# A change to a kernel

A Trainium2 kernel in raw Bass. Each change is traced through the code before it is run; then its result is given, and at the end why.

## The inputs

From the reference program:

~~~python
kernel_name = 'mk_vit_tower_cls_d1_tok_img1024_r4_6bd7bc'
~~~

The reference program's inputs, by name, type and shape:

~~~text
x: float32 [8, 5, 128, 128]
cls_tok: float32 [1, 1, 256]
L0_tok_W: float32 [320, 256]
L0_tok_gamma: float32 [256]
L0_attn_w_qkv: float32 [768, 256]
L0_attn_w_out: float32 [256, 256]
L0_attn_b_out: float32 [256]
L0_ffn_gamma: float32 [256]
L0_ffn_beta: float32 [256]
L0_ffn_router_w: float32 [8, 256]
L0_ffn_W1: float32 [8, 256, 1024]
L0_ffn_W2: float32 [8, 1024, 256]
~~~

## The kernel

This version passes the check below. Parts that the changes do not touch are left out, as marked.

~~~python
from contextlib import ExitStack
import concourse.bass as bass
import numpy as np
from concourse import mybir
F32 = mybir.dt.float32
BF16 = mybir.dt.bfloat16
I32 = mybir.dt.int32
ALU = mybir.AluOpType
ACT = mybir.ActivationFunctionType
AX = mybir.AxisListType
P = 128
B, C, IMG = 8, 5, 128
PATCH = 8
GRID = IMG // PATCH
D = 256
NTOK = GRID * GRID + 1
ROWS = B * NTOK
HEADS, HD = 16, 16
E, F = 8, 1024
KC = D // P
# ... lines 21 to 23 left out
TT = NTOK + 1
OC = (TT + 31) // 32 * 32
KT = TT // 3
BANK = 512
TILES = GRID
# ... lines 29 to 42 left out
def shape_tables():
# ... lines 44 to 59 left out
    valid[B:, 16] = 0
# ... lines 61 to 68 left out
class Steps:
    def __init__(self, eng, sem, apart=None):
        self.eng, self.sem, self.n, self.turn, self.apart = eng, sem, 0, 0, apart
    def done(self, ins, apart=None):
        ins.then_inc(self.sem, 1)
        self.n += 1
        wait(self.eng, self.sem, self.turn + self.n, apart or self.apart)
# ... lines 76 to 80 left out
def wait(eng, sem, value, apart=None):
    if not isinstance(value, int) or value > 0:
        eng.wait_ge(sem, value)
        if apart is not None and not isinstance(value, int):
            eng.sem_inc(apart, 1)
def vit_block(nc, x, cls_tok, tok_w, tok_gamma, w_qkv, w_out, b_out, f_gamma, f_beta, router_w, w1, w2,
# ... lines 87 to 99 left out
        def add(self, name, shape, dt=F32):
            t = at(name, shape, dt, self.end)
            self.end += size(shape, dt)
            return t
    with ctx:
        keep = Region(base[0])
        h_tok = keep.add("h_tok", [P, 17, D])
# ... lines 107 to 111 left out
        gam_t = keep.add("gam_t", [P, D])
        bout = keep.add("bout", [P, D])
        gam_f = keep.add("gam_f", [P, D])
        bet_f = keep.add("bet_f", [P, D])
        r_t = keep.add("r_t", [P, KC, E])
        bst = [keep.add(f"bst{n}", [P, 4, 6]) for n in range(2)]
        mv = [keep.add(f"mv{n}", [P, 4, 2]) for n in range(2)]
        rs = [keep.add(f"rs{n}", [P, 4]) for n in range(2)]
        nb = [keep.add(f"nb{n}", [P, 4]) for n in range(2)]
        mhalf = keep.add("mhalf", [P, 2])
        wo_t = keep.add("wo_t", [P, 4, D])
        lwt = keep.add("lwt", [P, SLOTS])
        gid = keep.add("gid", [P, SLOTS], I32)
        sid = keep.add("sid", [P, SLOTS], I32)
        eid = keep.add("eid", [1, SLOTS], I32)
        lgt = keep.add("lgt", [P, 17, E])
        unused = keep.add("unused", [P, 1])
        g_idx = keep.add("g_idx", [P, 2, 1], I32)
        s_idx = keep.add("s_idx", [P, 2, 1], I32)
        ph = Region(keep.end)
        pt = ph.add("pt", [P, 8, 3 * TT])
        wqkv_t = ph.add("wqkv_t", [P, KC, 3 * D])
# ... lines 134 to 140 stand in the diff
        assert st.end <= ph.end
        at_start = ph.end
        ao = Region(at_start)
        attn_t = ao.add("attn_t", [P, 4, B * TT])
        su = Region(at_start)
        wq_raw = su.add("wq_raw", [P, 6, D])
        wo_in = su.add("wo_in", [P, KC, D])
        wo_raw = su.add("wo_raw", [P, KC, 4, 4, 32])
        r_raw = su.add("r_raw", [E, D])
        tri_f = su.add("tri_f", [P, P])
        wt = su.add("wt", [FT, 3, D])
        xs = su.add("xs", [P, 2, NFEAT])
        xt = su.add("xt", [FT, 2, 3, P])
        zs = su.add("zs", [P, 2, D])
        assert su.end <= ao.end
        ro = Region(st.end)
# ... lines 157 to 181 left out
        assert ro2.end <= st.end
        fx = Region(keep.end)
        xg = fx.add("xg", [P, 2, D])
# ... lines 185 to 187 left out
        yb = fx.add("yb", [P, 2, D])
# ... lines 189 to 192 left out
        w2_sb = wr.add("w2_sb", [P, E, F // P, D])
# ... lines 194 to 199 left out
        zt = ov.add("zt", [P, KC, B * TT])
# ... lines 201 to 220 left out
        s_ps = ctx.enter_context(nc.psum_tensor("s_ps", [P, 2 * BANK], F32))
        st_ps = [ctx.enter_context(nc.psum_tensor(f"st_ps{i}", [P, 2 * BANK], F32)) for i in range(2)]
        o_ps = ctx.enter_context(nc.psum_tensor("o_ps", [P, BANK], F32))
        m_ps = ctx.enter_context(nc.psum_tensor("m_ps", [P, BANK], F32))
        bank = [s_ps[:, 0:BANK], s_ps[:, BANK:], st_ps[0][:, 0:BANK], st_ps[0][:, BANK:],
                st_ps[1][:, 0:BANK], st_ps[1][:, BANK:], o_ps[:, :], m_ps[:, :]]
        split_rows = nc.dram_tensor("split_rows", [3, 4, P, TT], BF16).ap()
        xn_rows = nc.dram_tensor("xn_rows", [ROWS, D], F32).ap()
        acc_rows = nc.dram_tensor("acc_rows", [ROWS + P, D], F32).ap()
        def sem(name):
            return ctx.enter_context(nc.semaphore(name))
        sp_passed, pool_passed, dve_passed = sem("sp_passed"), sem("pool_passed"), sem("dve_passed")
# ... lines 233 to 262 left out
        oa_ready, op_ready, h1_ready, u_ready, xa_ready, xg_done = (
            sem("oa_ready"), sem("op_ready"), sem("h1_ready"), sem("u_ready"), sem("xa_ready"), sem("xg_done"))
        bn3_done, bn4_done = sem("bn3_done"), sem("bn4_done")
        stats3, stats4, rstd3, rstd4 = sem("stats3"), sem("stats4"), sem("rstd3"), sem("rstd4")
        base_ready, xn_ready, xn_turned, xnt_ready, lg_ready, lg_read = (
            sem("base_ready"), sem("xn_ready"), sem("xn_turned"), sem("xnt_ready"), sem("lg_ready"), sem("lg_read"))
        xn_out, acc_out = [sem("xn_out0"), sem("xn_out1")], sem("acc_out")
# ... lines 270 to 283 left out
        at_b = attn_t[:, :, :].rearrange("p g (b t) -> p g b t", t=TT)
        at_grid = at_b[:, :, :, 1:NTOK].rearrange("p g b (h w) -> p g b h w", w=GRID)
# ... lines 286 to 311 left out
        PASSES = (B - 4) // 2
        def all_turns(eng, body, step=None, per=0):
# ... lines 314 to 322 left out
            body(B - 3, 1, "loop")
            body(B - 2, 0, "short")
            body(B - 1, 1, "last")
# ... lines 326 to 328 left out
        def all_steps(eng, body, step=None, per=0):
            for s in range(STEP0):
                body(s, s % 2)
            with eng.Fori(0, STEP_PASSES, 1) as i:
                if step is not None:
                    step.enter(i, 2 * per)
                body(2 * i + STEP0, STEP0 % 2)
                body(2 * i + (STEP0 + 1), (STEP0 + 1) % 2)
                if step is not None:
                    step.leave(STEP_PASSES)
            for s in range(STEP0 + 2 * STEP_PASSES, 12):
                body(s, s % 2)
        def some(w, count=TILES):
            return not isinstance(w, int) or 0 <= w < count
        def rows(w):
            return B if isinstance(w, int) and w == TILES else P
        def pair_end(pair):
            return min(2 * pair + 2, TILES + 1) if isinstance(pair, int) else 2 * pair + 2
# ... lines 347 to 359 left out
        def _(sp):
            for b in range(B):
# ... lines 362 to 371 left out
            def store_split(bb):
                wait(sp, rot_done, 4 * (bb + 1), apart=sp_passed)
                wait(sp, stack_in, 16 * LOADS * bb)
                sp.dma_start(split_rows.rearrange("r c p t -> p r c t"), parts[:, :, :, :]).then_inc(split_out, 16)
            def load_stack(bb, par, cold):
                wait(sp, split_out, 16 * (bb + 1), apart=sp_passed)
# ... lines 378 to 404 left out
            sp.wait_ge(norm_done, PRE + 4 * B)
            sp.wait_ge(proj_ready, 4 * B)
# ... lines 407 to 410 left out
            sp.wait_ge(oa_ready, TILES + 1)
# ... lines 412 to 414 left out
            acc_b = acc_rows[0:TILES * P].rearrange("(w b h) d -> b h w d", w=GRID, b=B)
            for b in range(B):
                sp.dma_start(out[b, 1:NTOK, :].rearrange("(h w) d -> h w d", w=GRID), acc_b[b]).then_inc(out_done, 16)
            sp.dma_start(out[:, 0, :], acc_rows[TILES * P:ROWS, :]).then_inc(out_done, 16)
            sp.wait_ge(out_done, 16 * (B + 1))
        @block.gpsimd
        def _(pool):
            step = Steps(pool, pool_step, apart=pool_passed)
# ... lines 423 to 427 left out
            def rstd(n, pair, q, ready, shift):
                p, m = (B, 1) if isinstance(pair, int) and pair == TILES // 2 else (P, 2)
                sl = slice(2 * q, 2 * q + m)
                step.done(pool.tensor_scalar(rs[n][0:p, sl], mv[n][0:p, sl, 1], EPS, None, ALU.add))
                last = pool.tensor_tensor(out=rs[n][0:p, sl], in0=rs[n][0:p, sl], in1=mhalf[0:p, 0:m], op=ALU.pow)
                if shift:
                    step.done(last)
                    step.done(pool.tensor_scalar(nb[n][0:p, sl], mv[n][0:p, sl, 0], -1.0, None, ALU.mult))
                    last = pool.tensor_tensor(out=nb[n][0:p, sl], in0=nb[n][0:p, sl], in1=rs[n][0:p, sl], op=ALU.mult)
                last.then_inc(ready, 1)
                wait(pool, ready, pair + 1, apart=pool_passed)
            def tokens_step(s, q):
                if some(s - 2, 9):
                    wait(pool, stats2, s - 1, apart=pool_passed)
                    if isinstance(s, int):
                        wait(pool, z_ready, 2 * (s - 2) - 2)
                    rstd(1, s - 2, q, rstd2, True)
                for k in range(2):
                    w = 2 * s + k - 2
                    if some(w):
                        wait(pool, normed, w + 1, apart=pool_passed)
                        pool.tensor_tensor(out=h_tok[:, w, :], in0=h_tok[:, w, :], in1=gam_t[:, :],
                                           op=ALU.mult).then_inc(gamma_done, 1)
                        wait(pool, gamma_done, w + 1, apart=pool_passed)
                if some(s, 8):
                    wait(pool, stats1, s + 1, apart=pool_passed)
                    rstd(0, s, q, rstd1, False)
            all_steps(pool, tokens_step, step, 4)
            def turn_rot(bb, c):
                wait(pool, rot_in, 4 * bb + c + 1)
                s = c
                step.done(pool.tensor_tensor(out=rot2[:, s, :], in0=rot2[:, s, :], in1=sin[:, :], op=ALU.mult))
                pool.tensor_tensor(out=rot1[:, s, :], in0=rot1[:, s, :], in1=rot2[:, s, :],
                                   op=ALU.add).then_inc(x_ready, 1)
            def rest1(bb, c):
# ... lines 463 to 465 left out
                pool.tensor_tensor(out=rot2[:, s, :], in0=rot1[:, s, :], in1=parts[:, 0, c, :],
                                   op=ALU.subtract).then_inc(r_ready, 1)
            def rest2(bb, c):
                wait(pool, p2_ready, 4 * bb + c + 1)
                s = c
                pool.tensor_tensor(out=parts[:, 2, c, :], in0=rot2[:, s, :], in1=parts[:, 1, c, :],
                                   op=ALU.subtract).then_inc(rot_done, 1)
            def max_parts(bb, g):
                s = g % 2
                wait(pool, s_read, HEADS * bb + 4 * g + 4, apart=pool_passed)
                wait(pool, mt_ready, 4 * bb + g - 1, apart=pool_passed)
                step.done(pool.tensor_scalar(mneg[:, s, :, :], mx[:, s, :, :], -1.0, None, ALU.mult))
                step.done(pool.tensor_copy(mpt[:, s, :, 0, :], mneg[:, s, :, :]))
                step.done(pool.tensor_tensor(out=mres[:, :, :], in0=mneg[:, s, :, :], in1=mpt[:, s, :, 0, :], op=ALU.subtract))
                step.done(pool.tensor_copy(mpt[:, s, :, 1, :], mres[:, :, :]))
                pool.tensor_tensor(out=mpt[:, s, :, 2, :], in0=mres[:, :, :], in1=mpt[:, s, :, 1, :],
                                   op=ALU.subtract).then_inc(mp_ready, 1)
# ... lines 483 to 490 left out
                        rest1(b + 2, c)
                        if c < 3:
                            rest2(b + 2, c)
                if kind != "last":
                    max_parts(b + 1, 1)
                if mids:
                    rest2(b + 2, 3)
            pool.wait_ge(small_in, 16 * SMALL_DMAS)
            pool.tensor_scalar(vv[0:KT, :, 2, :, HD:32], vv[0:KT, :, 2, :, HD:32], tab[0:KT, T_VM:T_VM + 1], None,
                               ALU.mult).then_inc(init_done, 1)
            for bb in range(2):
                for c in range(4):
                    rest1(bb, c)
                    rest2(bb, c)
            all_turns(pool, turn, step, PER_TURN)
            def norms_step(s, q):
# ... lines 507 to 516 stand in the diff
                        p = rows(w)
                        wait(pool, u_ready, w + 1, apart=pool_passed)
# ... lines 519 to 525 stand in the diff
                for n in (1, 2):
                    pool.tensor_tensor(out=vals[:, half, 3 + n, :], in0=vals[:, half, 2, :],
                                       in1=wpart[:, n, half].unsqueeze(2).to_broadcast([P, 17, SLOTS]),
                                       op=ALU.mult).then_inc(wv_ready, 1)
            pool.wait_ge(gid_ready, 1)
            pool.wait_ge(xn_out[0], 16 * 10)
            pool.wait_ge(xn_out[1], 16 * 9)
            pool.wait_ge(acc_out, 16 * 3)
            def gather(t, par):
                wait(pool, x_turned, t - 1)
                wait(pool, xg_in[par], 8 * (t - par), apart=pool_passed)
                step.done(pool.tensor_copy(g_idx[:, par, :], gid[:, bass.ds(t, 1)]))
                pool.indirect_dma_start(xg[:, par, :], None, xn_rows[:, :],
                                        bass.IndirectOffsetOnAxis(g_idx[:, par, :], 0)).then_inc(xg_in[par], 16)
            def scatter(t, par):
                wait(pool, y_added, 16 * t, apart=pool_passed)
                step.done(pool.tensor_copy(s_idx[:, par, :], sid[:, bass.ds(t, 1)]))
                wait(pool, y_ready, t + 1, apart=pool_passed)
# ... lines 544 to 560 left out
        def _(act):
            act.dma_start(eye[:, :], eye_in).then_inc(tok_in, 16)
            act.dma_start(gam_t[:, :], tok_gamma.unsqueeze(0).to_broadcast([P, D])).then_inc(tok_in, 16)
            act.dma_start(h_tok[0:B, 16, :], cls_tok[0].to_broadcast([B, D])).then_inc(tok_in, 16)
# ... lines 565 to 572 left out
            for dst, src in ((bout, b_out), (gam_f, f_gamma), (bet_f, f_beta)):
                act.dma_start(dst[:, :], src.unsqueeze(0).to_broadcast([P, D])).then_inc(small_in, 16)
            def copy_x(w, par):
                wait(act, tok_turned, w - 1)
                act.activation(xs[:, par, :].rearrange("p (r q) -> p r q", q=PATCH), xin[:, :, w, :],
                               ACT.Copy).then_inc(xs_ready, 1)
            def copy_h(w, par):
                wait(act, tok_proj, w + 1)
                act.activation(h_tok[:, w, :], bank[2 + par][:, 0:D], ACT.Copy).then_inc(h_raw, 1)
            def copy_zt(w, par):
                wait(act, z_turned, w + 1)
                if rows(w) == B:
                    src = bank[4 + par][:, 0:KC * B].rearrange("p (k b) -> p k b", k=KC)
                    act.activation(zt_b[:, :, :, 0], src, ACT.Copy).then_inc(zt_written, 1)
                    return
                src = bank[4 + par][:, 0:D].rearrange("p (k b h) -> p k b h", k=KC, b=B)
                for k in range(KC):
                    last = act.activation(zt_grid[:, k, :, :, w], src[:, k, :, :], ACT.Copy)
                last.then_inc(zt_written, 1)
            def make_z(w, k, q):
                p, slot = rows(w), 2 * q + k
                act.activation(zs[0:p, k, :], h_tok[0:p, w, :], ACT.Identity, bias=nb[1][0:p, slot:slot + 1],
                               scale=rs[1][0:p, slot:slot + 1]).then_inc(z_ready, 1)
            def tokens_step(s, q):
                if some(s - 3, 9):
                    wait(act, rstd2, s - 2)
                for k in range(2):
                    if some(2 * s + k - 6, TILES + 1):
                        make_z(2 * s + k - 6, k, 1 - q)
                for k in range(2):
                    w = 2 * s + k
                    if some(w + 2):
                        copy_x(w + 2, k)
                    if some(w):
                        copy_h(w, k)
                for k in range(2):
                    if some(2 * s + k - 6, TILES + 1):
# ... lines 610 to 612 left out
            all_steps(act, tokens_step)
            def part1(bb, c):
# ... lines 615 to 617 left out
                act.activation(parts[:, 0, c, :], rot1[:, c, :], ACT.Copy).then_inc(p1_ready, 1)
            def part2(bb, c):
                wait(act, r_ready, 4 * bb + c + 1)
                act.activation(parts[:, 1, c, :], rot2[:, c, :], ACT.Copy).then_inc(p2_ready, 1)
            def copy_z(bb):
                wait(act, v_ready, 3 * bb)
                act.activation(zb[:, :, :], zt_b[:, :, bb, :], ACT.Copy).then_inc(zb_ready, 1)
            def copy_v(bb, par, t):
# ... lines 626 to 628 left out
                src = m_ps[0:KT, 0:D].rearrange("p (h i) -> p h i", i=HD)
                scale = tab[0:KT, T_VM:T_VM + 1] if t == 2 else 1.0
                act.activation(dst, src, ACT.Copy, scale=scale).then_inc(v_written, 1)
            def copy_mt(bb, g):
                wait(act, mt_ready, 4 * bb + g + 1)
                act.activation(mtb[:, g % 2, :], m_ps[0:12, :].bitcast(BF16)[:, 0:TT], ACT.Copy).then_inc(mt_copied, 1)
            def copy_ob(bb, g):
                wait(act, ob_ready, 4 * bb + g + 1)
                act.activation(at_b[:, g, bb, :], ob[:, 0:TT], ACT.Copy).then_inc(norm_done, 1)
# ... lines 638 to 661 left out
                        if j == 13:
                            copy_mt(b + 1, 0)
                    if kind in ("first", "loop") and j == 15:
                        copy_z(b + 2)
            act.wait_ge(init_done, INIT)
            act.wait_ge(zt_done, 1)
            act.wait_ge(pt_cleared, 1)
            act.sem_inc(exp_done, PRE)
            copy_z(0)
            for bb in range(2):
                for c in range(4):
                    part1(bb, c)
                    part2(bb, c)
                if bb == 0:
                    for t in range(3):
                        copy_v(0, 0, t)
# ... lines 678 to 690 stand in the diff
                return act.activation(dst, src, ACT.Identity, bias=nb[n][0:p, slot:slot + 1],
# ... lines 692 to 717 stand in the diff
            act.wait_ge(norm_done, PRE + 4 * B)
# ... lines 719 to 724 stand in the diff
            act.dma_start(acc_rows[TILES * P:ROWS, :], h_tok[0:B, TILES, :]).then_inc(acc_out, 16)
            act.dma_start(acc_rows[ROWS:ROWS + P, :], h_tok[:, 0, :]).then_inc(acc_out, 16)
            act.wait_ge(ro_d, 1)
            act.activation(prob[:, :, :], tmp8[:, :, :], ACT.Exp, scale=1.0 / TEMP).then_inc(ex_ready, 1)
            act.activation(unused[:, :], tab[:, 0:1], ACT.Silu)
            def copy_xgt(t, par):
                wait(act, x_turned, t + 1)
                act.activation(xgt[:, par, :, :], bank[4][:, 0:D].rearrange("p (k q) -> p k q", k=KC),
                               ACT.Copy).then_inc(xgt_ready, 1)
            def silu(t, par):
                wait(act, g2_ready, t - 1)
                for half in range(2):
                    wait(act, g1_ready, 2 * t + half + 1)
                    act.activation(ht[:, par, half * 4:half * 4 + 4, :],
                                   bank[2 * par + half].rearrange("p (c q) -> p c q", c=4), ACT.Silu).then_inc(silu_done, 1)
            act.wait_ge(list_ready, 1)
# ... lines 741 to 746 left out
        def _(dve):
# ... lines 748 to 750 left out
            def setup_qkv():
                dve.wait_ge(raw_in, 16 * RAW_DMAS)
                for n in range(3):
                    dve.wait_ge(setup_ready, n + 1)
                    dve.tensor_copy(wqkv_t[:, :, 2 * n * P:(2 * n + 2) * P].rearrange("p k (o q) -> p o k q", o=2),
                                    bank[6 + n % 2].rearrange("p (o k q) -> p o k q", o=2, k=KC)).then_inc(setup_read, 1)
            def setup_out():
# ... lines 758 to 761 left out
                for n in range(2):
                    dve.wait_ge(setup_ready, n + 4)
                    dve.tensor_copy(wo_t[:, 2 * n:2 * n + 2, :].rearrange("p g d -> p (g d)"),
                                    bank[n]).then_inc(setup_read, 1)
                dve.wait_ge(setup_ready, 6)
                dve.tensor_copy(r_t[:, :, :], bank[0][:, 0:KC * E].rearrange("p (k e) -> p k e", k=KC)).then_inc(setup_read, 1)
            dve.wait_ge(tok_in, 16 * TOK_DMAS)
            dve.tensor_copy(eyeb[:, :], eye[:, :]).then_inc(raw_ready, 1)
            def copy_xt(w, par):
                wait(dve, tok_turned, w + 1)
                wait(dve, tok_proj, w - 1)
                dve.tensor_copy(xt[:, par, :, :], bank[par][0:FT, 0:3 * P].rearrange("p (c q) -> p c q", c=3)).then_inc(xt_ready, 1)
            def moments(n, pair, q, bn_done, ready):
                wait(dve, bn_done, pair_end(pair), apart=dve_passed)
                for k in range(2):
                    if some(2 * pair + k, TILES + 1):
                        p = rows(2 * pair + k)
                        last = dve.bn_aggr(mv[n][0:p, 2 * q + k, :], bst[n][0:p, 2 * q + k, :])
                last.then_inc(ready, 1)
            def tokens_step(s, q):
                if some(2 * s + 1):
                    copy_xt(2 * s + 1, 1)
                for k in range(2):
                    w = 2 * s + k - 4
                    if some(w, TILES + 1):
                        p = rows(w)
                        wait(dve, gamma_done, w + 1 if p == P else TILES, apart=dve_passed)
                        if p == B:
                            wait(dve, rstd2, s - 3)
                        dve.bn_stats(bst[1][0:p, 2 * q + k, :], h_tok[0:p, w, :]).then_inc(bn2_done, 1)
                if some(s - 2, 9):
                    moments(1, s - 2, q, bn2_done, stats2)
                for k in range(2):
                    w, slot = 2 * s + k - 2, 2 * (1 - q) + k
                    if some(w):
                        wait(dve, rstd1, s)
                        dve.tensor_scalar(h_tok[:, w, :], h_tok[:, w, :], mv[0][:, slot, 0:1], rs[0][:, slot:slot + 1],
                                          ALU.subtract, ALU.mult).then_inc(normed, 1)
                for k in range(2):
                    w = 2 * s + k
                    if some(w):
                        wait(dve, h_raw, w + 1, apart=dve_passed)
                        dve.bn_stats(bst[0][:, 2 * q + k, :], h_tok[:, w, :]).then_inc(bn1_done, 1)
                        if k == 0 and some(w + 2):
                            copy_xt(w + 2, 0)
                if some(s, 8):
                    moments(0, s, q, bn1_done, stats1)
# ... lines 809 to 811 left out
            all_steps(dve, tokens_step)
            dve.wait_ge(xs_ready, TILES)
            dve.memset(qs[SPLIT:P, :, :, :], 0.0).then_inc(qs_cleared, 1)
            dve.wait_ge(zt_written, TILES + 1)
# ... lines 816 to 818 left out
            def rotate(bb, c):
                wait(dve, proj_ready, 4 * bb + c + 1)
                wait(dve, rot_done, 4 * (bb - 1) + c + 1, apart=dve_passed)
                dve.stream_shuffle(rot2[:, c, :], m_ps[:, 0:TT], ROTATE)
                dve.tensor_tensor(out=rot1[:, c, :], in0=m_ps[:, 0:TT], in1=cos[:, :], op=ALU.mult).then_inc(rot_in, 1)
# ... lines 824 to 831 left out
            def normal(bb, g, stage):
# ... lines 833 to 838 left out
                elif stage == 2:
                    step.done(dve.tensor_tensor(out=oq_b[:, :, 0:HD], in0=ot_b[:, :, 0:HD],
                                                in1=rec[:, :].unsqueeze(2).to_broadcast([P, OC // 32, HD]),
                                                op=ALU.mult))
# ... lines 843 to 863 left out
            dve.memset(o_ps[:, D:OC], 1.0).then_inc(o_cleared, 1)
# ... lines 865 to 867 left out
            for bb in range(2):
                for i in range(6):
                    n = 4 * bb + i
                    if i < 4:
                        src = bank[FIRST_BANKS[bb][i]][:, 0:TT]
# ... lines 873 to 875 left out
                        dve.tensor_tensor(out=rot1[:, i, :], in0=src, in1=cos[:, :], op=ALU.mult).then_inc(rot_in, 1)
                    if 1 <= i < 5:
                        dve.wait_ge(turned0, n)
                        dve.tensor_tensor(out=rot2[:, i - 1, :], in0=rot2[:, i - 1, :], in1=sin[:, :],
                                          op=ALU.mult).then_inc(sined0, 1)
                    if i >= 2:
                        dve.wait_ge(sined0, n - 1)
                        dve.wait_ge(rot_in, n - 1)
                        dve.tensor_tensor(out=rot1[:, i - 2, :], in0=rot1[:, i - 2, :], in1=rot2[:, i - 2, :],
                                          op=ALU.add).then_inc(x_ready, 1)
            dve.tensor_tensor(out=h_tok[:, 0:TILES, :], in0=h_tok[:, 0:TILES, :],
                              in1=bout[:, :].unsqueeze(1).to_broadcast([P, TILES, D]),
                              op=ALU.add).then_inc(bias_added, 1)
            dve.tensor_tensor(out=h_tok[0:B, 16, :], in0=h_tok[0:B, 16, :], in1=bout[0:B, :],
                              op=ALU.add).then_inc(bias_added, 1)
            setup_out()
            all_turns(dve, turn, step, 8)
            for g in (2, 3):
                for stage in range(4):
                    normal(B - 1, g, stage)
            def norms_step(s, q):
                for k in range(2):
                    w = 2 * s + k
                    if some(w, TILES + 1):
                        p = rows(w)
                        wait(dve, op_ready, w + 1)
                        dve.tensor_tensor(out=h_tok[0:p, w, :], in0=bank[k][0:p, 0:D], in1=h_tok[0:p, w, :],
                                          op=ALU.add).then_inc(h1_ready, 1)
# ... lines 904 to 917 stand in the diff
                    w, slot = 2 * s + k - 2, 2 * (1 - q) + k
                    if some(w, TILES + 1):
                        p = rows(w)
                        wait(dve, u_ready, w + 1, apart=dve_passed)
# ... lines 922 to 934 stand in the diff
                        p = rows(w)
                        wait(dve, lg_ready, w + 1)
                        dve.tensor_copy(lgt[0:p, w, :], bank[4 + k][0:p, 0:E]).then_inc(lg_read, 1)
            dve.sem_inc(lg_read, PRE)
            dve.wait_ge(bias_added, 2)
            all_steps(dve, norms_step)
            def b17(ap):
                return ap.unsqueeze(2).to_broadcast([P, 17, E])
            desc = tab[:, T_DESC:T_DESC + E].unsqueeze(1).to_broadcast([P, 17, E])
            dve.wait_ge(lg_read, PRE + TILES + 1)
            step.done(dve.tensor_reduce(out=col[0][:, :], in_=lgt[:, :, :], op=ALU.max, axis=AX.X))
            dve.tensor_tensor(out=tmp8[:, :, :], in0=lgt[:, :, :], in1=b17(col[0][:, :]), op=ALU.subtract).then_inc(ro_d, 1)
            dve.wait_ge(ex_ready, 1)
            step.done(dve.tensor_reduce(out=col[0][:, :], in_=prob[:, :, :], op=ALU.add, axis=AX.X))
            step.done(dve.reciprocal(col[1][:, :], col[0][:, :]))
            step.done(dve.tensor_tensor(out=prob[:, :, :], in0=prob[:, :, :], in1=b17(col[1][:, :]), op=ALU.mult))
            for k in range(2):
                step.done(dve.tensor_reduce(out=topw[:, k, :], in_=prob[:, :, :], op=ALU.max, axis=AX.X))
                step.done(dve.tensor_tensor(out=tmp8[:, :, :], in0=prob[:, :, :], in1=b17(topw[:, k, :]), op=ALU.is_equal))
                step.done(dve.tensor_tensor(out=tmp8[:, :, :], in0=tmp8[:, :, :], in1=desc, op=ALU.mult))
                step.done(dve.tensor_reduce(out=col[0][:, :], in_=tmp8[:, :, :], op=ALU.max, axis=AX.X))
                step.done(dve.tensor_tensor(out=sel[k][:, :, :], in0=desc, in1=b17(col[0][:, :]), op=ALU.is_equal))
                if k == 0:
                    step.done(dve.scalar_tensor_tensor(out=prob[:, :, :], in0=sel[0][:, :, :], scalar=-4.0,
                                                       in1=prob[:, :, :], op0=ALU.mult, op1=ALU.add))
            step.done(dve.tensor_tensor(out=tmp8[:, :, :], in0=sel[0][:, :, :], in1=sel[1][:, :, :], op=ALU.add))
            dve.tensor_tensor(out=mask[:, :, :], in0=tmp8[:, :, :], in1=b17(tab[:, T_VALID:T_VALID + 17]),
                              op=ALU.mult).then_inc(mask_ready, 1)
            tw = topw[:, :, :].rearrange("p k t -> p (k t)")
            step.done(dve.tensor_copy(wpart[:, 0, :], tw))
            step.done(dve.tensor_tensor(out=wres[:, :], in0=tw, in1=wpart[:, 0, :], op=ALU.subtract))
            step.done(dve.tensor_copy(wpart[:, 1, :], wres[:, :]))
            step.done(dve.tensor_tensor(out=wpart[:, 2, :], in0=wres[:, :], in1=wpart[:, 1, :], op=ALU.subtract))
            dve.wait_ge(rank_ready, 2)
            step.done(dve.tensor_copy(tot[:, :, :], bank[1][:, 0:17 * E].rearrange("p (t e) -> p e t", e=E)))
            step.done(dve.tensor_tensor_scan(cum[:, :, :].rearrange("p e t -> p (e t)"), tab[:, T_RESET:T_END],
                                             tot[:, :, :].rearrange("p e t -> p (e t)"), 0.0, ALU.mult, ALU.add))
            step.done(dve.tensor_tensor(out=tot[:, :, :], in0=cum[:, :, :], in1=tot[:, :, :], op=ALU.subtract))
# ... lines 973 to 975 left out
            step.done(dve.tensor_tensor_scan(ntl[:, 1, :], tab[:, T_VALID:T_VALID + E], ntl[:, 0, :], 0.0, ALU.mult, ALU.add))
            step.done(dve.tensor_tensor(out=ntl[:, 2, :], in0=ntl[:, 1, :], in1=ntl[:, 0, :], op=ALU.subtract))
            step.done(dve.tensor_scalar(ntl[:, 2, :], ntl[:, 2, :], float(P), None, ALU.mult))
            step.done(dve.tensor_tensor(out=posn[:, :, :], in0=bank[0][:, 0:17 * E].rearrange("p (t e) -> p t e", e=E),
# ... lines 980 to 982 left out
            for k in range(2):
                step.done(dve.tensor_tensor(out=tmp8[:, :, :], in0=posn[:, :, :], in1=sel[k][:, :, :], op=ALU.mult))
# ... lines 985 to 993 left out
            dve.wait_ge(xn_out[0], 16 * 10)
            dve.wait_ge(xn_out[1], 16 * 9)
            for k in range(2):
# ... lines 997 to 1001 left out
                for n, src in ((0, tab[:, T_IDHI:T_IDHI + 17]), (1, tab[:, T_IDLO:T_IDLO + 17]), (3, wpart[:, 0, half])):
                    dve.tensor_tensor(out=vals[:, half, n, :], in0=vals[:, half, 2, :], in1=b17n(src, SLOTS), op=ALU.mult)
# ... lines 1004 to 1011 left out
            step.done(dve.tensor_copy(lst[:, :, :], bank[2][:, 0:6 * SLOTS].rearrange("p (v s) -> p v s", v=6)))
            step.done(dve.scalar_tensor_tensor(out=lst[:, 0, :], in0=lst[:, 0, :], scalar=float(P), in1=lst[:, 1, :],
                                               op0=ALU.mult, op1=ALU.add))
# ... lines 1015 to 1017 left out
            step.done(dve.tensor_scalar(lst[:, 2, :], lst[:, 2, :], -1.0, 1.0, ALU.mult, ALU.add))
            step.done(dve.scalar_tensor_tensor(out=lst[:, 0, :], in0=lst[:, 2, :], scalar=tab[:, T_DUMMY:T_DUMMY + 1],
                                               in1=lst[:, 0, :], op0=ALU.mult, op1=ALU.add))
# ... lines 1021 to 1026 left out
            def scale_y(t, par):
                wait(dve, g2_ready, t + 1)
                wait(dve, y_added, 16 * (t - 1))
                dve.tensor_scalar(yb[:, par, :], bank[5 + par][:, 0:D], lwt[:, bass.ds(t, 1)], None, ALU.mult).then_inc(y_ready, 1)
# ... lines 1031 to 1039 left out
        def _(pe):
            def mm(out_, lhs, rhs, start, stop):
                return pe.matmul(out_, lhs, rhs, start=start, stop=stop)
            def setup_qkv():
                pe.wait_ge(raw_in, 16 * RAW_DMAS)
                for n in range(3):
                    wait(pe, setup_read, n - 1)
                    for a in range(2):
                        for k in range(KC):
                            c0 = (2 * a + k) * P
                            last = pe.transpose(bank[6 + n % 2][:, c0:c0 + P], wq_raw[:, 2 * n + a, k * P:(k + 1) * P], eye[:, :])
                    last.then_inc(setup_ready, 1)
            def setup_out():
                pe.wait_ge(raw_ready, 3)
                for n in range(2):
                    for a in range(2):
                        for o in range(KC):
                            c0 = (2 * a + o) * P
                            last = pe.transpose(bank[n][:, c0:c0 + P],
# ... lines 1059 to 1061 left out
                for k in range(KC):
                    last = pe.transpose(bank[0][:, k * E:(k + 1) * E], r_raw[:, k * P:(k + 1) * P], eye[0:E, 0:E])
                last.then_inc(setup_ready, 1)
                pe.wait_ge(setup_read, 6)
            def turn_x(w, par):
                wait(pe, xs_ready, w + 1)
                wait(pe, xt_ready, w - 1)
                for c in range(3):
                    last = pe.transpose(bank[par][0:FT, c * P:(c + 1) * P], xs[:, par, CUT[c]:CUT[c] + FT], eye[:, :])
                last.then_inc(tok_turned, 1)
            def project(w, par):
                wait(pe, xt_ready, w + 1)
                wait(pe, h_raw, w - 1)
                for c in range(3):
                    last = mm(bank[2 + par][:, 0:D], xt[:, par, c, :], wt[:, c, :], c == 0, c == 2)
                last.then_inc(tok_proj, 1)
            def turn_z(w, par, p=P):
                wait(pe, z_ready, w + 1)
                for k in range(KC):
                    last = pe.transpose(bank[4 + par][:, k * p:(k + 1) * p], zs[0:p, par, k * P:(k + 1) * P], eye[0:p, 0:p])
                last.then_inc(z_turned, 1)
            def tokens_step(s, q):
                for k in range(2):
                    w = 2 * s + k
                    if some(w + 1):
                        turn_x(w + 1, 1 - k)
                    if some(w):
                        project(w, k)
                    if some(w - 6, TILES + 1):
                        turn_z(w - 6, k, rows(w - 6))
# ... lines 1092 to 1095 left out
            all_steps(pe, tokens_step)
            def wide(ps, lhs, rhs):
                for t in range(3):
                    l = lhs(t)
                    if t == 1:
                        a = BANK - TT
                        mm(ps[0:KT, TT:BANK], l, rhs[:, 0:a], True, True)
                        mm(ps[0:KT, BANK:2 * TT], l, rhs[:, a:TT], True, True)
                    else:
                        last = mm(ps[0:KT, t * TT:(t + 1) * TT], l, rhs, True, True)
# ... lines 1106 to 1117 left out
            def weigh(bb, par, g, t):
# ... lines 1119 to 1123 left out
                for j in range(4):
                    h = 4 * g + j
                    last = mm(o_ps[32 * j:32 * j + 32, 0:TT], vv[:, par, t, h, :],
# ... lines 1127 to 1129 left out
            def misc(use, prev):
# ... lines 1131 to 1133 left out
                if what == "p":
                    for k in range(KC):
                        last = mm(m_ps[:, 0:TT], wqkv_t[:, k, n_ * P:(n_ + 1) * P], zt_b[:, k, bb, :], k == 0, k == KC - 1)
                    last.then_inc(proj_ready, 1)
                elif what == "v":
                    wait(pe, zb_ready, bb + 1)
                    for k in range(KC):
                        last = mm(m_ps[0:KT, 0:D], zb[:, k, n_ * KT:(n_ + 1) * KT], wqkv_t[:, k, 2 * D:3 * D], k == 0, k == KC - 1)
# ... lines 1142 to 1168 left out
            pe.wait_ge(o_cleared, 1)
            for bb in range(2):
                for c in range(4):
                    for k in range(KC):
                        last = mm(bank[FIRST_BANKS[bb][c]][:, 0:TT], wqkv_t[:, k, c * P:(c + 1) * P], zt_b[:, k, bb, :],
                                  k == 0, k == KC - 1)
                    last.then_inc(proj_ready, 1)
            prev = (0, "p", 1, 3)
            for t in range(3):
                use = (0, "v", 0, t)
                misc(use, prev)
                prev = use
            setup_out()
            pe.wait_ge(init_done, INIT)
            pe.wait_ge(qs_cleared, 1)
            pe.sem_inc(pv_done, PRE)
# ... lines 1185 to 1195 stand in the diff
                for k in range(KC):
                    last = pe.transpose(bank[2 + par][:, k * p:(k + 1) * p], xn[0:p, slot, k * P:(k + 1) * P], eye[0:p, 0:p])
                last.then_inc(xn_turned, 1)
            def logits(w, par, p=P):
                wait(pe, xnt_ready, w + 1)
                wait(pe, lg_read, PRE + w - 1)
                for k in range(KC):
                    last = mm(bank[4 + par][0:p, 0:E], xnt[:, par, k, 0:p], r_t[:, k, :], k == 0, k == KC - 1)
                last.then_inc(lg_ready, 1)
            def norms_step(s, q):
                for k in range(2):
                    w = 2 * s + k
# ... lines 1208 to 1214 stand in the diff
            pe.wait_ge(norm_done, PRE + 4 * B)
            all_steps(pe, norms_step)
            pe.wait_ge(mask_ready, 1)
            flat = mask[:, :, :].rearrange("p t e -> p (t e)")
            mm(bank[0][:, 0:17 * E], trib[:, :], flat, True, True).then_inc(rank_ready, 1)
            mm(bank[1][:, 0:17 * E], onesb[:, :], flat, True, True).then_inc(rank_ready, 1)
            for c in range(34):
                if c % 17 == 0:
                    pe.wait_ge(oh_ready, c // 17 + 1)
                    pe.wait_ge(wv_ready, 2 * (c // 17 + 1))
                last = mm(bank[2][:, 0:6 * SLOTS], ohp[:, c, :], vals[:, c, :, :].rearrange("p v s -> p (v s)"), c == 0, c == 33)
            last.then_inc(list_ready, 1)
            def turn_g(t, par):
                wait(pe, xg_in[par], 8 * (t - par) + 16)
                wait(pe, xgt_ready, t)
                for k in range(KC):
                    last = pe.transpose(bank[4][:, k * P:(k + 1) * P], xg[:, par, k * P:(k + 1) * P], eye[:, :])
                last.then_inc(x_turned, 1)
            def gemm1(t, par):
                wait(pe, xgt_ready, t + 1)
                wait(pe, w1_ready, KC * (t + 1))
                for half in range(2):
                    wait(pe, silu_done, 2 * t - 3 + half)
                    for c in range(4):
                        for k in range(KC):
                            f0 = (half * 4 + c) * P
                            last = mm(bank[2 * par + half][:, c * P:(c + 1) * P], w1c[:, par, k, f0:f0 + P],
                                      xgt[:, par, k, :], k == 0, k == KC - 1)
                    last.then_inc(g1_ready, 1)
            def gemm2(t, par, e):
                wait(pe, y_ready, t - 1)
                for c in range(F // P):
                    if c % 4 == 0:
                        wait(pe, silu_done, 2 * t + c // 4 + 1)
                    last = mm(bank[5 + par][:, 0:D], ht[:, par, c, :], w2_sb[:, e, c, :], c == 0, c == F // P - 1)
# ... lines 1250 to 1267 left out
def kernel(x, cls_tok, L0_tok_W, L0_tok_gamma, L0_attn_w_qkv, L0_attn_w_out, L0_attn_b_out, L0_ffn_gamma,
# ... lines 1269 to 1278 left out
    args["out"] = nc.dram_tensor("out", (B, NTOK, D), F32, kind="ExternalOutput").ap()
# ... lines 1280 to 1282 left out
~~~

## The check

Each version is built for the chip and then run in the instruction-level simulator with its race detector on. The run must end, and the outputs must be finite and agree with the reference within bounds. A version can fail by a data race, a semaphore race, a deadlock, NaN or inf, wrong values, a read of memory that it has not written, or a refusal by the build. The simulator fills memory that was never written with NaN and refuses most reads of bytes that still belong to an earlier tile.

## Change 1, to the kernel above

~~~diff
--- before.py
+++ after.py
@@ -134,7 +134,7 @@
         cos = ph.add("cos", [P, TT])
         sin = ph.add("sin", [P, TT])
         st = Region(keep.end)
-        oa = st.add("oa", [P, 2, 4, P])
+        oa = st.add("oa", [P, 4, 4, P])
         xnt = st.add("xnt", [P, 2, KC, P])
         xn = st.add("xn", [P, 4, D])
         ut = st.add("ut", [P, 4, D])
@@ -507,10 +507,6 @@
                 if some(s, 9):
                     wait(pool, stats3, s + 1, apart=pool_passed)
                     rstd(0, s, q, rstd3, True)
-                if some(s - 1, 9):
-                    wait(pool, stats4, s, apart=pool_passed)
-                    wait(pool, xa_ready, 2 * (s - 1) - 2, apart=pool_passed)
-                    rstd(1, s - 1, 1 - q, rstd4, True)
                 for k in range(2):
                     w = 2 * s + k - 2
                     if some(w, TILES + 1):
@@ -519,7 +515,10 @@
                         pool.tensor_tensor(out=h_tok[0:p, w, :], in0=h_tok[0:p, w, :], in1=ut[0:p, 2 * (1 - q) + k, :],
                                            op=ALU.add).then_inc(base_ready, 1)
                         wait(pool, base_ready, w + 1, apart=pool_passed)
-            all_steps(pool, norms_step, step, 6)
+                if some(s - 1, 9):
+                    wait(pool, stats4, s, apart=pool_passed)
+                    rstd(1, s - 1, 1 - q, rstd4, False)
+            all_steps(pool, norms_step, step, 4)
             for k in range(2):
                 half = slice(17 * k, 17 * k + 17)
                 pool.wait_ge(wp_ready, k + 1)
@@ -678,13 +677,13 @@
             all_turns(act, turn)
             copy_ob(B - 1, 2)
             copy_ob(B - 1, 3)
-            def copy_oa(w, par):
-                wait(act, op_ready, w - 1)
+            def copy_oa(w, slot):
+                wait(act, op_ready, w - 3)
                 if rows(w) == B:
-                    act.activation(oa[:, par, :, 0:B], at_b[:, :, :, 0], ACT.Copy).then_inc(oa_ready, 1)
+                    act.activation(oa[:, slot, :, 0:B], at_b[:, :, :, 0], ACT.Copy).then_inc(oa_ready, 1)
                 else:
                     for g in range(4):
-                        last = act.activation(oa[:, par, g, :].rearrange("p (b h) -> p b h", b=B),
+                        last = act.activation(oa[:, slot, g, :].rearrange("p (b h) -> p b h", b=B),
                                               at_grid[:, g, :, :, w], ACT.Copy)
                     last.then_inc(oa_ready, 1)
             def norm(dst, src, n, slot, p):
@@ -692,26 +691,20 @@
                                       scale=rs[n][0:p, slot:slot + 1])
             def norms_step(s, q):
                 for k in range(2):
-                    if some(2 * s + k + 1, TILES + 1):
-                        copy_oa(2 * s + k + 1, 1 - k)
-                for k in range(2):
                     w = 2 * s + k - 2
                     if some(w, TILES + 1):
                         p, slot = rows(w), 2 * (1 - q) + k
                         wait(act, rstd3, s)
                         norm(ut[0:p, slot, :], h_tok[0:p, w, :], 0, slot, p).then_inc(u_ready, 1)
                 for k in range(2):
-                    w = 2 * s + k - 4
-                    if some(w, TILES + 1):
-                        p, slot = rows(w), 2 * q + k
-                        wait(act, rstd4, s - 1)
-                        wait(act, xn_out[k], 8 * (w - k))
-                        norm(xn[0:p, slot, :], ut[0:p, slot, :], 1, slot, p).then_inc(xa_ready, 1)
+                    if some(2 * s + k + 2, TILES + 1):
+                        copy_oa(2 * s + k + 2, 2 * (1 - q) + k)
                 for k in range(2):
                     w = 2 * s + k - 6
                     if some(w, TILES + 1):
                         p, slot = rows(w), 2 * (1 - q) + k
                         wait(act, xn_turned, w + 1)
+                        wait(act, xn_out[k], 8 * (w - k) + 16)
                         act.dma_start(xn_rows[bass.ds(w * P, p), :], xn[0:p, slot, :]).then_inc(xn_out[k], 16)
                         act.activation(xnt[:, k, :, 0:p], bank[2 + k][:, 0:KC * p].rearrange("p (k q) -> p k q", k=KC),
                                        ACT.Copy).then_inc(xnt_ready, 1)
@@ -719,6 +712,7 @@
             for k in range(2):
                 act.sem_inc(xn_out[k], 16)
             copy_oa(0, 0)
+            copy_oa(1, 1)
             all_steps(act, norms_step)
             act.wait_ge(base_ready, TILES + 1)
             act.dma_start(acc_rows[0:TILES * P].rearrange("(w p) d -> p w d", p=P), h_tok[:, 0:TILES, :]).then_inc(acc_out, 16)
@@ -904,14 +898,22 @@
                     w, slot = 2 * s + k - 4, 2 * q + k
                     if some(w, TILES + 1):
                         p = rows(w)
-                        wait(dve, xa_ready, w + 1)
-                        dve.tensor_tensor(out=xn[0:p, slot, :], in0=xn[0:p, slot, :], in1=gam_f[0:p, :],
-                                          op=ALU.mult).then_inc(xg_done, 1)
+                        wait(dve, xn_out[k], 8 * (w - k))
+                        dve.wait_ge(stats4, s - 1)
+                        dve.scalar_tensor_tensor(out=xn[0:p, slot, :], in0=ut[0:p, slot, :], scalar=mv[1][0:p, slot, 0:1],
+                                                 in1=gam_f[0:p, :], op0=ALU.subtract, op1=ALU.mult).then_inc(xg_done, 1)
                     w = 2 * s + k
                     if some(w, TILES + 1):
                         p = rows(w)
                         wait(dve, h1_ready, w + 1, apart=dve_passed)
                         dve.bn_stats(bst[0][0:p, 2 * q + k, :], h_tok[0:p, w, :]).then_inc(bn3_done, 1)
+                    w, slot = 2 * s + k - 4, 2 * q + k
+                    if some(w, TILES + 1):
+                        p = rows(w)
+                        wait(dve, xg_done, w + 1)
+                        wait(dve, rstd4, s - 1)
+                        dve.scalar_tensor_tensor(out=xn[0:p, slot, :], in0=xn[0:p, slot, :], scalar=rs[1][0:p, slot:slot + 1],
+                                                 in1=bet_f[0:p, :], op0=ALU.mult, op1=ALU.add).then_inc(xn_ready, 1)
                 if some(s, 9):
                     moments(0, s, q, bn3_done, stats3)
                 for k in range(2):
@@ -922,13 +924,6 @@
                         dve.bn_stats(bst[1][0:p, slot, :], ut[0:p, slot, :]).then_inc(bn4_done, 1)
                 if some(s - 1, 9):
                     moments(1, s - 1, 1 - q, bn4_done, stats4)
-                for k in range(2):
-                    w, slot = 2 * s + k - 4, 2 * q + k
-                    if some(w, TILES + 1):
-                        p = rows(w)
-                        wait(dve, xg_done, w + 1)
-                        dve.tensor_tensor(out=xn[0:p, slot, :], in0=xn[0:p, slot, :], in1=bet_f[0:p, :],
-                                          op=ALU.add).then_inc(xn_ready, 1)
                 for k in range(2):
                     w = 2 * s + k - 6
                     if some(w, TILES + 1):
@@ -1185,11 +1180,11 @@
             all_turns(pe, turn)
             for t in range(3):
                 weigh(B - 1, 1, 3, t)
-            def out_project(w, par, p=P):
+            def out_project(w, k, slot, p):
                 wait(pe, oa_ready, w + 1)
                 wait(pe, h1_ready, w - 1)
                 for g2 in range(4):
-                    last = mm(bank[par][0:p, 0:D], oa[:, par, g2, 0:p], wo_t[:, g2, :], g2 == 0, g2 == 3)
+                    last = mm(bank[k][0:p, 0:D], oa[:, slot, g2, 0:p], wo_t[:, g2, :], g2 == 0, g2 == 3)
                 last.then_inc(op_ready, 1)
             def turn_xn(w, par, slot, p):
                 wait(pe, xn_ready, w + 1)
@@ -1208,7 +1203,7 @@
                     if some(w - 6, TILES + 1):
                         turn_xn(w - 6, k, 2 * (1 - q) + k, rows(w - 6))
                     if some(w, TILES + 1):
-                        out_project(w, k, rows(w))
+                        out_project(w, k, 2 * q + k, rows(w))
                 for k in range(2):
                     if some(2 * s + k - 6, TILES + 1):
                         logits(2 * s + k - 6, k, rows(2 * s + k - 6))
~~~

### Trace

1. The hunks, in order.
- `oa` grows from `[P, 2, 4, P]` to `[P, 4, 4, P]`.
- Pool `norms_step`: the `rstd4` block moves after the base adds, loses the `xa_ready` wait, and passes `shift=False`. `per` goes 6 to 4.
- Act: `copy_oa` uses four slots and waits `op_ready` at `w - 3`. Copies run two tiles ahead. The second `norm` into `xn` goes, and the `xn_out[k]` wait moves before the store DMA. A prologue `copy_oa(1, 1)` is added.
- DVE: two `scalar_tensor_tensor` replace Act's norm and the gamma and beta ops. They touch `xn`, `ut`, `mv[1]`, `rs[1]`, `stats4`, `rstd4`, `xn_out`, `xg_done`, `xn_ready`.
- PE: `out_project` takes a bank index and an `oa` slot.

2. Space. `st` holds oa 8192 + xnt 2048 + xn 4096 + ut 4096 = 18432 bytes. `pt` alone is 8*774*4 = 24768 bytes at the same start, so `st.end <= ph.end` holds and, of the tensors in `ph`, the grown `oa` still lies over `pt` only. Act writes it after `norm_done` reaches `PRE + 4 * B`, the end of attention. `ro = Region(st.end)` shifts by 4096 bytes; its members and the placement of `wr` are left out, so the limit there cannot be formed.

3. Arithmetic. Old: (ut·rs − mean·rs)·gam + bet. New: `(ut - mean) * gam`, then `* rs + bet`. The same value up to rounding. `nb[1]` has no norms-phase reader left, which matches `False`.

4. Step count. `rstd` with shift calls `step.done` three times, without it once: 3 + 1 = 4 per step, equal to `per` 4, and `step.enter(i, 2 * per)` follows.

5. Does `oa` get overwritten early? The prologue fills tiles 0 and 1 in slots 0 and 1. Step 0 copies 2 and 3 into `2*(1-0)+k` = 2, 3. Step 1 copies tile 4 into slot 0 with `op_ready >= 1`, so tile 0 has been projected. Step 6 copies 14 and 15 into slots 2 and 3 at counts 11 and 12. Step 7 copies 16 into slot 0 at 13, so tile 12 is done. PE reads `2 * q + k`: tile 4 at s=2 reads slot 0. The mapping is w mod 4 on both sides. In the Fori, `rows` takes the 128-row path; the old body met tile 16 at s=7, so a loop right for it ends by s=6, where the new one reaches only 15. No fault.

6. Is `stats4` right for the first DVE op? At step s it handles pair s-2 and waits `stats4 >= s-1`; `moments(1, s - 1, ...)` in step s-1 gives s-1. The slot is `2 * q + k`; step s-1 wrote `1 - q'` = q. For s=2 the wait is 1, for s=10 it is 9. `ut` of that tile was already awaited by DVE through `u_ready` for `bn_stats` in step s-1.

7. Second op: it waits `xg_done >= w+1`, the completion of its own in-place input, needed because the Trainium skill's Vector engine page says the DRAIN does not make a same-engine read-after-write safe. It also waits `rstd4 >= s-1`, which Pool reaches in step s-1. s=2 needs 1 and Pool step 1 gives 1. Tile 16 at s=10 needs 9 and Pool step 9 gives 9.

8. Is `ut` overwritten while DVE still reads it? Act at step s writes pair s-1 into the slots of pair s-3. DVE now reads pair s-3 in step s-1, later than the old base read. Act waits `rstd3 >= s`, which Pool signals after `stats3 >= s`, which DVE's `moments(0, s-1)` signals. That call is queued after both first ops of step s-1, and the Trainium skill's tensor engine page calls the DVE queue strict FIFO. The chain covers it. Pool's base read of pair s-3 sits in step s-2, before its `rstd3` of step s-1.

9. `xn` reuse. Pair p = s-2 overwrites pair p-2. The wait `8 * (w - k)` is 16p. `xn_out[k]` begins with 16 from `sem_inc`, and p-1 finished DMAs give 16p, so pair p-2 is stored. That DMA is issued after `xn_turned`, so PE's read is covered too. s=3: 16. s=4: 32, the DMA of pair 0. s=10: 128 = 16 + 7*16, pair 6 stored. This holds.

10. Can two DMAs share `xn_out[k]` in flight, whose partial counts the Trainium skill's DMA page warns can fill a wait? The new line waits `8 * (w - k) + 16` = 16(p+1) before pair p is issued, that is, all earlier ones finished. Pair 0 waits 16, pair 8 on k=0 waits 144 = 16 + 8*16. One DMA at a time; DVE's threshold 16p is crossed by one definite DMA. The final totals 160 and 144 match `16 * 10` and `16 * 9`.

11. `rs[1]` and `mv[1]`. Pool at step s writes `rs[1]` for pair s-1 over pair s-3, read by DVE's second op in step s-1. Pool waits `stats4 >= s`, signalled later in DVE's queue in step s. DVE's `bn_aggr` at step s overwrites `mv[1]` of pair s-3, read by Pool in step s-2; DVE has passed `rstd4 >= s-1` earlier in step s. The removed `xa_ready` wait guarded Act's read, which no longer exists.

12. `rs[0]`/`nb[0]`: Pool step s overwrites pair s-2, read by Act in step s-1. Pool passed `u_ready` for those tiles in its step s-1 base loop. Unchanged.

13. PSUM. `turn_xn` reuses `bank[2 + k]`; PE passed `xnt_ready` for the earlier tile in `logits` in the step before. `xnt[k]` is rewritten after `xn_turned` of a transpose queued behind that tile's `logits`. Banks 0 and 1 keep `h1_ready >= w-1`.

14. Is there a cycle? DVE step s needs `rstd4` s-1 from Pool step s-1. That needs `u_ready` from Act step s-1, whose `rstd3` s-1 comes from Pool step s-2. DVE also needs the `xn_out` DMA of pair s-4, issued in Act step s-1 after PE step s-1, which needs `xn_ready` from DVE step s-2. Act's `copy_oa` at step s needs PE's tile 2s+k-2, step s-1; that needs `oa_ready` from Act step s-2. Every edge points backwards, so no cycle.

15. Operands: `mv[1][0:p, slot, 0:1]` and `rs[1][0:p, slot:slot + 1]` are per-partition SBUF scalars, and all tensor inputs start at partition 0, so no quadrant mismatch. The new DVE waits carry no `apart`, like the `op_ready` and `rstd1` waits; nothing printed requires one.

16. Weighing. The riskiest new access is DVE's late read of `ut`, closed by `wait(act, rstd3, s)` through `stats3`; next is the `xn` overwrite, closed by `wait(dve, xn_out[k], 8 * (w - k))`. What remains is the hidden placement above `st.end` and small rounding before the router. The forecast is a pass.

Verdict before the run: it passes the check (chance of passing: 86 in 100).

### Result

The version passed the check.

## Why change 1 passed

A near version failed with a semaphore race:

~~~text
SemaphoreRace: DVE (I-4394) waits for semaphore $183 xn_out0 >= 32, which can be met by Activation (I-2889) (incremented it to 32) and also by Activation (I-2997) (incremented it to 48): on hardware the wait may pass after either.
~~~

From that version to this one (the hunks that bear on the fault; 10 others are left out):

~~~diff
--- before.py
+++ after.py
@@ -701,8 +698,12 @@
                         norm(ut[0:p, slot, :], h_tok[0:p, w, :], 0, slot, p).then_inc(u_ready, 1)
                 for k in range(2):
+                    if some(2 * s + k + 2, TILES + 1):
+                        copy_oa(2 * s + k + 2, 2 * (1 - q) + k)
+                for k in range(2):
                     w = 2 * s + k - 6
                     if some(w, TILES + 1):
                         p, slot = rows(w), 2 * (1 - q) + k
                         wait(act, xn_turned, w + 1)
+                        wait(act, xn_out[k], 8 * (w - k) + 16)
                         act.dma_start(xn_rows[bass.ds(w * P, p), :], xn[0:p, slot, :]).then_inc(xn_out[k], 16)
                         act.activation(xnt[:, k, :, 0:p], bank[2 + k][:, 0:KC * p].rearrange("p (k q) -> p k q", k=KC),
~~~

The easiest place to break is the completion count of the stores into `xn_rows`. The edit moves the reuse wait for `xn` from Act to DVE: `wait(dve, xn_out[k], 8 * (w - k))`. In the kernel before the change Act made that wait itself at 16(s-2), ahead of its store of pair s-3. By then 16 from `sem_inc` plus 16 for each of the s-3 earlier stores had to be in, so one store per semaphore was in flight. Only the last store on each semaphore had no such wait before it, and after it only the final totals are awaited.

Now `wait(act, xn_out[k], 8 * (w - k) + 16)` keeps that rule. Pair p is issued only at 16(p+1), which is the initial 16 plus p finished stores. DVE's wait for 32 at s=4 can therefore be met only by pair 0's store.

The near version lacks that Act line. Its message says DVE's `xn_out0 >= 32` could be met by the Activation increment to 32 and also by the one to 48. These are likely the stores of pairs 0 and 1. The other differences (`oa` slots, order of `rstd4` and of `bn_stats`) do not order two stores.

The rule against a second increment that is ordered neither after the wait nor after the counted increments is the message's. The DMA page of the Trainium skill gives the chip's ground: two DMAs in flight on one semaphore can fill a wait between them. The near version on a chip: not run.

The trace in hindsight. The forecast was right. Step 10 decided it: it asks whether two stores share `xn_out[k]` in flight and closes this with the added Act wait; its 16, 144, 160 and 144 recount correctly. Step 14 is false in "Every edge points backwards": Pool step s needs `stats4 >= s` from DVE step s, and Act's `xn_turned`, PE's `xnt_ready` and DVE's `lg_ready` waits are also met within the same step. Those edges still form no cycle in the printed order. Step 2 left the region above `st.end` open, and step 5 inferred the loop's end; the build and the run settle both. The pass also settles the rounding doubt of step 16 for the tested inputs.

To carry over. When a wait on a DMA semaphore moves from the issuing engine to a consumer, check that the issuer still waits for the earlier DMA's full count before it issues the next one on that semaphore, or that the next one is ordered after the consumer's wait.
